# Macaron transformer block: quantised and gated feed-forward layers, two causal attentions

A Trainium2 kernel in raw Bass, and a series of changes to it. Each change is traced through the code, then its result is given.

The kernel keeps the residual `X` in SBUF and passes it through integer and gated feed-forward layers and two causal attention layers, with one instruction stream per engine. Outside attention, TensorE works in units that alternate between two four-bank halves of PSUM; it counts each on `pe_unit`, and ScalarE and VectorE count their reads on `act_unit` and `dve_unit`. In attention it fills a ring of three two-bank slots, counted on `ring_filled` and freed through `ring_act` and `ring_dve`, while banks 6 and 7 collect the weighted values. GpSimd presets constant slots and stages values and weights. Loads from the sync queue count on `w_in` or `x_in`, and the eleven loads that ScalarE issues count on `k_in`.

## The inputs

The reference program's inputs, by name, type and shape:

~~~text
L0_attn_X: float32 [2, 1024, 128]
L0_attn_W_KQV: float32 [384, 128]
L0_attn_W_O: float32 [128, 128]
L0_ffn_weight_q: int8 [128, 128]
L0_ffn_weight_scale: float32 [128]
L0_ffn_bias: float32 [128]
L1_attn_w_q: float32 [16, 64, 128]
L1_attn_w_k: float32 [16, 64, 128]
L1_attn_w_v: float32 [16, 64, 128]
L1_attn_w_o: float32 [1024, 128]
L1_ffn_w_gate: int32 [384, 128]
L1_ffn_w_up: int32 [384, 128]
L1_ffn_w_down: int32 [128, 384]
~~~

## The kernel

This version passes the check below. Parts that the changes do not touch are left out, as marked.

~~~python
from contextlib import ExitStack
import concourse.bass as bass
from concourse import mybir
ALU = mybir.AluOpType
ACT = mybir.ActivationFunctionType
AX = mybir.AxisListType
F32 = mybir.dt.float32
BF16 = mybir.dt.bfloat16
I32 = mybir.dt.int32
I64 = mybir.dt.int64
P = 128
B = 2
S = 1024
T = S // P
H = 16
D0 = P // H
D1 = 64
HID = 384
HC = HID // P
SLOTS = 8
GH = 4
G = B * H // GH
GB = H // GH
VW = 66
NP = H // 2
LN_EPS = 1e-5
Q_EPS = 1e-6
MAGIC = 1.5 * 2.0**23
SCALE0 = float(D0) ** -0.5
SCALE1 = float(D1) ** -0.5
W_SCALE = 1.0 / 127.0
RING = 3
Q_PARTS = (0, 0, 1, 1, 0, 2)
K_PARTS = (0, 1, 0, 1, 2, 0)
SHIFT_SLOT = 6
def plan_units():
    units = []
    def int_ffn(s):
        for b in range(B):
            units.append((("turn", s, b), "A"))
            units.append((("mm", s, b), "V"))
    def gated_ffn(s):
        for b in range(B):
            units.append((("turn", s, b), "A"))
            for c in range(HC):
                units.append((("up", s, b, c), "AV"))
            units.append((("mm", s, b), "V"))
# ... lines 48 to 63 left out
UNITS = plan_units()
UNIT_AT = {key: n for n, (key, _) in enumerate(UNITS)}
def filled(key):
    return UNIT_AT[key] + 1
def read_by(engine, n):
    return sum(engine in who for _, who in UNITS[: n + 1])
def grouped(widths):
    steps = []
    for t, w in widths:
        n = 1 if w > 512 else 2 if w > 256 else 4
        steps += [(t, j, n) for j in range(0, GH, n)]
    return steps
MAX_STEPS = grouped([(t, (t + 1) * P) for t in range(T)])
EXP_STEPS = grouped([(t, (T - t) * P) for t in range(T)])
# ... lines 78 to 106 left out
    def __init__(self, steps, times=1, after=None):
        self.steps, self.times = steps, times
        self.before = after
        self.n0 = after.n0 + after.times * len(after.steps) if after else 0
        self.c0 = {e: (after.c0[e] + after.times * after.reads(e)) if after else 0 for e in "AV"}
        assert self.n0 % RING == 0 and (times == 1 or len(steps) % RING == 0)
    def reads(self, e, upto=None):
        return sum(s[-1] == e for s in self.steps[:upto])
    def filled(self, k, i):
        return self.n0 + k + 1 + i * len(self.steps)
    def read(self, e, k, i):
        return self.c0[e] + self.reads(e, k + 1) + i * self.reads(e)
    def bank(self, k):
        return 2 * ((self.n0 + k) % RING)
# ... lines 121 to 133 left out
GROUP_FIRST = Turn(
# ... lines 135 to 138 left out
GROUP_LOOP = Turn(2 * group_steps(True, True, True, True), (G - 2) // 2, GROUP_FIRST)
GROUP_LAST = Turn(
    group_steps(True, True, True, False) + group_steps(True, False, False, False), 1, GROUP_LOOP
)
PROJECT = [("proj_q", 0, None, "A"), ("proj_k", 0, None, "V"), ("proj_v", 0, None, "V")]
def pair_turns():
    turns, after = [], GROUP_LAST
    for _ in range(B):
        first = Turn(PROJECT, 1, after)
        loop = Turn(2 * pair_steps(True), (NP - 2) // 2, first)
        last = Turn(pair_steps(True) + pair_steps(False), 1, loop)
        turns.append((first, loop, last))
        after = last
    return turns
PAIR_TURNS = pair_turns()
def macaron_block_kernel(nc, x, w_kqv, w_o0, w_int, w_scale, bias, w_q, w_k, w_v, w_o1, w_gate, w_up,
                         w_down, ident, ident_b, mask_q, mask_k, head_mask, rope_cos, rope_sin, out):
    ctx = ExitStack()
    with ctx:
        def sb(name, shape, dt=F32):
            return ctx.enter_context(nc.sbuf_tensor(name, shape, dt))
        def sem(name):
            return ctx.enter_context(nc.semaphore(name))
        X = sb("X", [P, B, T, P])
        work = sb("work", [P, 2, B, T, P])
        D = work[:, 0]
        W = work[:, 1]
        XQ = sb("XQ", [P, B, T, P], BF16)
        XQT = sb("XQT", [P, B, S], BF16)
        XT = sb("XT", [P, B, S])
        ffn_h = sb("ffn_h", [P, HC, S])
        big = sb("big", [P, 16384])
        Pr = sb("Pr", [P, 2, GH, S])
        ffn_g = Pr[:, 0, 2:4, :]
        V0 = sb("V0", [P, G, T, GH * D0])
        VS = sb("VS", [P, 2, T, GH, 32])
        OT = sb("OT", [P, S])
# ... lines 176 to 190 left out
        wd_s = sb("wd_s", [P, HC, P])
        id_s = sb("id_s", [P, P])
        idb_s = sb("idb_s", [P, P], BF16)
        mq_s = sb("mq_s", [P, P], BF16)
        mk_s = sb("mk_s", [P, P], BF16)
        hm_s = sb("hm_s", [P, 2])
        bigb = big[:, :].bitcast(BF16)
        Qs = bigb[:, 0:16384].rearrange("p (n t s c) -> p n t s c", n=B * NP, t=T, s=SLOTS)
        Ks = bigb[:, 16384:32768].rearrange("p (n t s c) -> p n t s c", n=B * NP, t=T, s=SLOTS)
        KT = work[:, :, :, :, :].rearrange("p w b t c -> p (w b t c)").bitcast(BF16).rearrange(
            "p (r h s) -> p r h s", r=2, h=GH)
        QT = ffn_h[:, 0].bitcast(BF16).rearrange("p (n s) -> p n s", n=2)
        QmT = ffn_h[:, 1].bitcast(BF16).rearrange("p (n s) -> p n s", n=2)
        Q1 = big[:, 0:4096].rearrange("p (r h s) -> p r h s", r=2, h=2)
        K1 = big[:, 4096:8192].rearrange("p (r h s) -> p r h s", r=2, h=2)
        YT = big[:, 8192:16384].rearrange("p (n s) -> p n s", n=NP)
        Pr1 = Pr[:, 0, 0:2, :]
        VA = Pr[:, 1, :, :].rearrange("p a s -> p (a s)")[:, 0:2 * T * 2 * VW].rearrange(
            "p (r t h c) -> p r t h c", r=2, t=T, h=2)
        Y1 = OT[:, :].rearrange("p (t c) -> p t c", t=T)
        ws1 = sb("ws1", [P, 2, 2, P])
        prf = Pr[:, :, :, :].rearrange("p r h s -> p (r h s)")
        cosT = prf[:, 0:2048].rearrange("p (t c) -> p t c", t=T)
        sinT = prf[:, 2048:4096].rearrange("p (t c) -> p t c", t=T)
        R = prf[:, 4096:5120].rearrange("p (t c) -> p t c", t=4)
        R2 = prf[:, 5120:6144].rearrange("p (t c) -> p t c", t=4)
        raw_gu = ffn_h[:, 0, 0:2 * HID].bitcast(I32).rearrange("p (a c) -> p a c", a=2)
        raw_int = ffn_h[:, 2, 0:2 * P].bitcast(I64)
        raw_d = ffn_h[:, 1, 0:HID].bitcast(I32).rearrange("p (a c) -> p a c", a=HC)
        ps = ctx.enter_context(nc.psum_tensor("ps", [P, 8, 512], F32))
        def banks(b, n):
            return ps[:, b:b + n, :].rearrange("p a c -> p (a c)")
        def ubank(key):
            return 4 * (UNIT_AT[key] % 2)
        x_in, w_in, k_in = sem("x_in"), sem("w_in"), sem("k_in")
        wprep = sem("wprep")
        centred, squared, var_ready, sd_ready = sem("centred"), sem("squared"), sem("var_ready"), sem("sd_ready")
        norm_ready = sem("norm_ready")
        pe_unit, act_unit, dve_unit = sem("pe_unit"), sem("act_unit"), sem("dve_unit")
        split_done, dups_done, slots_set = sem("split_done"), sem("dups_done"), sem("slots_set")
        ring_filled, ring_act, ring_dve = sem("ring_filled"), sem("ring_act"), sem("ring_dve")
        ring_read = {"A": ring_act, "V": ring_dve}
        shift_ready, acts_laid = sem("shift_ready"), sem("acts_laid")
        v_staged, vs_set = sem("v_staged"), sem("vs_set")
        pv0, acc0_saved = sem("pv0"), sem("acc0_saved")
        pv1, acc1_saved = sem("pv1"), sem("acc1_saved")
        rows_set, q_cleared, w_staged = sem("rows_set"), sem("q_cleared"), sem("w_staged")
        dve_step = sem("dve_step")
        pe_gate = sem("pe_gate")
        out_done = sem("out_done")
        block = ctx.enter_context(nc.Block())
        x_v = x.rearrange("(b t p) c -> p b t c", b=B, t=T)
        o_v = out.rearrange("(b t p) c -> p b t c", b=B, t=T)
        @block.sync
        def _(sp):
            for b in range(B):
                sp.dma_start(X[:, b], x_v[:, b]).then_inc(x_in, 16)
            sp.dma_start(wkqv_s[:], w_kqv).then_inc(w_in, 16)
            sp.dma_start(wo0_s[:], w_o0).then_inc(w_in, 16)
            sp.dma_start(cosT, rope_cos).then_inc(w_in, 16)
            sp.dma_start(sinT, rope_sin).then_inc(w_in, 16)
            for n, w in enumerate((w_q, w_k, w_v)):
                sp.dma_start(wqkv1[:, n, :], w).then_inc(w_in, 16)
            sp.dma_start(wo1_s[:], w_o1.rearrange("(n p) c -> p n c", p=P)).then_inc(w_in, 16)
            for b in range(B):
                sp.wait_ge(dve_unit, read_by("V", UNIT_AT[("mm", 5, b)]))
                sp.dma_start(o_v[:, b], X[:, b]).then_inc(out_done, 16)
            sp.wait_ge(out_done, 16 * B)
        W_LOADS = 8
        FREE = 2
        @block.gpsimd
        def _(pool):
            g = nc.gpsimd
            g.memset(Qs[:, :, :, 6:8, :].rearrange("p n t s c -> p (n t) (s c)"), 0.0)
            g.memset(Ks[:, :, :, 6:8, :].rearrange("p n t s c -> p (n t) (s c)"), 0.0).then_inc(slots_set, 1)
            g.memset(VS[:], 0.0).then_inc(vs_set, 1)
            pool.wait_ge(slots_set, 1)
            g.memset(Ks[:, :, :, SHIFT_SLOT, :].rearrange("p n t (h d) -> p (n t) h d", h=2)[:, :, :, 0:3],
                     1.0).then_inc(slots_set, 1)
            pool.wait_ge(vs_set, 1)
            g.memset(VS[:, :, :, :, D0:D0 + 1].rearrange("p r t h c -> p (r t h) c"), 1.0).then_inc(vs_set, 1)
            def stage_values(group, r):
                g.tensor_copy(VS[:, r, :, :, 0:D0],
                              V0[:, group].rearrange("p t (h d) -> p t h d", h=GH)).then_inc(v_staged, 1)
            pool.wait_ge(vs_set, 2)
            pool.wait_ge(act_unit, read_by("A", UNIT_AT[("qkv", B - 1, 1)]))
            stage_values(0, 0)
            stage_values(1, 1)
            with pool.Fori(1, G // 2) as i:
                for r in range(2):
                    pool.wait_ge(pv0, T * (2 * i + r - 1) + FREE)
                    stage_values(2 * i + r, r)
            pool.wait_ge(ring_filled, GROUP_LAST.filled(len(GROUP_LAST.steps) - 1, 0))
            g.memset(Q1[D1:P, 0], 0.0).then_inc(q_cleared, 1)
            g.memset(Q1[D1:P, 1], 0.0).then_inc(q_cleared, 1)
            g.memset(K1[D1:P], 0.0).then_inc(rows_set, 1)
            pool.wait_ge(rows_set, 1)
            g.memset(K1[D1:D1 + 1], 1.0).then_inc(rows_set, 1)
            pool.wait_ge(pv0, T * G + FREE)
            pool.wait_ge(rows_set, 2)
            g.memset(VA[:, :, :, :, D1:D1 + 1].rearrange("p r t h c -> p (r t h) c"), 1.0).then_inc(rows_set, 1)
            def stage_weights(pair, r):
                g.tensor_copy(ws1[:, r], wqkv1[:, 0:2, bass.ds(pair * P, P)]).then_inc(w_staged, 1)
            def weights_of(turn, k, i, pair, r):
                pool.wait_ge(ring_filled, turn.filled(k, i))
                stage_weights(pair, r)
            n = len(pair_steps(True))
            proj_k = [k for k, s in enumerate(pair_steps(True)) if s[0] == "proj_k"][0]
            for b, (first, loop, last) in enumerate(PAIR_TURNS):
                if b == 0:
                    stage_weights(0, 0)
                else:
                    weights_of(PAIR_TURNS[b - 1][2], proj_k, 0, 0, 0)
                stage_weights(1, 1)
                with pool.Fori(0, loop.times) as i:
                    for r in range(2):
                        weights_of(loop, r * n, i, 2 * i + 2 + r, r)
        @block.scalar
        def _(act):
            a = nc.scalar
            for n, (dst, src) in enumerate(((raw_int, w_int), (wsc_s[:], w_scale), (bias_s[:], bias),
                                            (id_s[:], ident), (idb_s[:], ident_b), (mq_s[:], mask_q),
                                            (mk_s[:], mask_k), (hm_s[:], head_mask),
                                            (raw_gu[:, 0, :], w_gate), (raw_gu[:, 1, :], w_up),
                                            (raw_d, w_down.rearrange("(n p) c -> p n c", p=P)))):
                act.dma_start(dst, src).then_inc(k_in, 16)
            def unit(key):
                act.wait_ge(pe_unit, filled(key))
            def ln_square(s, b):
                act.wait_ge(centred, B * s + b + 1)
                a.activation(W[:, b], D[:, b], ACT.Square).then_inc(squared, 1)
            def ln_root(s, b):
                act.wait_ge(var_ready, B * s + b + 1)
                a.activation(stats[:, 3, b, :], stats[:, 2, b, :], ACT.Sqrt).then_inc(sd_ready, 1)
            def turned(s, b, dst, bf=False):
                key = ("turn", s, b)
                unit(key)
                src = banks(ubank(key), 1).bitcast(BF16) if bf else banks(ubank(key), 2)
                a.activation(dst, src, ACT.Copy).then_inc(act_unit, 1)
            def norm(s):
                for b in range(B):
                    ln_square(s, b)
                for b in range(B):
                    ln_root(s, b)
            def gated(s):
                norm(s)
                for b in range(B):
                    turned(s, b, XT[:, b])
                    for c in range(HC):
                        key = ("up", s, b, c)
                        unit(key)
                        last = ("up", s, b, c - 2) if c >= 2 else ("up", s, b - 1, c + 1) if b else None
                        if last:
                            act.wait_ge(dve_unit, read_by("V", UNIT_AT[last]))
                        a.activation(ffn_g[:, c % 2 if b == 0 else (c + 1) % 2], banks(ubank(key), 2),
                                     ACT.Silu).then_inc(act_unit, 1)
# ... lines 347 to 350 left out
            for b in range(B):
                turned(1, b, XT[:, b])
                for half in range(2):
# ... lines 354 to 357 left out
                    a.activation(V0[:, b * GB:(b + 1) * GB, t0:t0 + 4, :].rearrange("p g t c -> p t g c"),
                                 src.rearrange("p t (g c) -> p t g c", g=GB), ACT.Copy).then_inc(act_unit, 1)
                    act.wait_ge(split_done, 2 * b + half + 1)
                    for stack, parts in ((Qs, Q_PARTS), (Ks, K_PARTS)):
                        for slot, part in enumerate(parts):
# ... lines 363 to 367 left out
            def group_turn(turn, i, g0):
                base, par = g0
                done = 0
                for k, (kind, ahead, arg, reader) in enumerate(turn.steps):
                    if kind == "heads":
                        done += 1
                        continue
                    if reader != "A":
                        continue
                    slot = banks(turn.bank(k), 2)
                    r = (par + done + ahead) % 2
                    if kind == "k":
                        act.wait_ge(ring_filled, turn.filled(k, i))
                        src = slot.bitcast(BF16).rearrange("p (n s) -> p n s", n=2)
                        for hh in range(2):
                            ins = a.activation(KT[:, r, hh::2, :], src, ACT.Copy, scale=hm_s[:, hh:hh + 1])
                        ins.then_inc(ring_act, 1)
                    if kind == "exp":
                        t, j, n = arg
                        w = (T - t) * P
                        if j == 0:
                            act.wait_ge(pv0, T * (base + done) + t + 1)
                        act.wait_ge(ring_filled, turn.filled(k, i))
                        src = slot.rearrange("p (n c) -> p n c", n=n)[:, :, 0:w]
                        a.activation(Pr[:, t % 2, j:j + n, 0:w], src, ACT.Exp, scale=SCALE0).then_inc(ring_act, 1)
                        if t == T - 1:
                            act.wait_ge(pv0, T * (base + done + 1) + FREE)
                            a.activation(OT[:], banks(6, 2), ACT.Copy).then_inc(acc0_saved, 1)
            act.wait_ge(k_in, 16 * 11)
            group_turn(GROUP_FIRST, 0, (0, 0))
            with act.Fori(0, GROUP_LOOP.times) as i:
                group_turn(GROUP_LOOP, i, (2 * i, 0))
            group_turn(GROUP_LAST, 0, (G - 2, 0))
            act.wait_ge(ring_dve, GROUP_LAST.read("V", len(GROUP_LAST.steps) - 1, 0))
            for b in range(B):
                a.activation(D[:, b].rearrange("p t (g c) -> p t g c", g=GB),
                             acts[:, b * GB:(b + 1) * GB].rearrange("p g t c -> p t g c"), ACT.Copy).then_inc(acts_laid, 1)
            for b in range(B):
                key = ("acts", b)
                unit(key)
                a.activation(XT[:, b], banks(ubank(key), 2), ACT.Copy).then_inc(act_unit, 1)
# ... lines 409 to 415 left out
            def pair_turn(turn, i, pair, first_pair, par=0):
                done = 0
                for k, (kind, h, t, reader) in enumerate(turn.steps):
                    here = (par + done) % 2
                    if reader == "A":
                        act.wait_ge(ring_filled, turn.filled(k, i))
                        slot = banks(turn.bank(k), 2)
                        if kind == "proj_q":
# ... lines 424 to 428 left out
                        if kind == "exp":
                            w = (T - t) * P
                            act.wait_ge(pv1, T * (2 * (pair + first_pair + done) + h) + t + 1)
                            a.activation(Pr1[:, t % 2, 0:w], slot[:, 0:w], ACT.Exp, scale=SCALE1).then_inc(ring_act, 1)
                    if kind == "yT" and h == 1:
                        done += 1
            for b, (first, loop, last) in enumerate(PAIR_TURNS):
                if b == 0:
                    act.wait_ge(rows_set, 3)
                pair_turn(first, 0, 0, b * NP, 1)
                with act.Fori(0, loop.times) as i:
# ... lines 440 to 443 left out
        def _(dve):
            v = nc.vector
            steps = [0, None, 0]
            def link(ins):
                ins.then_inc(dve_step, 1)
                steps[0] += 1
                dve.wait_ge(dve_step, steps[0] if steps[1] is None else steps[0] + steps[1] * steps[2])
            def small(ap):
                return ap.unsqueeze(2).to_broadcast([P, T, P])
            v.sem_inc(pv0, FREE)
            v.sem_inc(pv1, FREE)
            dve.wait_ge(x_in, 16 * B)
            def centre(s, b):
                link(v.reduce_sum(stats[:, 0, b, :], X[:, b], AX.X))
                link(v.tensor_scalar(stats[:, 1, b, :], stats[:, 0, b, :], 1.0 / P, None, ALU.mult))
                v.tensor_tensor(D[:, b], X[:, b], small(stats[:, 1, b, :]), ALU.subtract).then_inc(centred, 1)
            def variance(s, b):
                dve.wait_ge(squared, B * s + b + 1)
                link(v.reduce_sum(stats[:, 0, b, :], W[:, b], AX.X))
                v.tensor_scalar(stats[:, 2, b, :], stats[:, 0, b, :], 1.0 / P, LN_EPS, ALU.mult,
                                ALU.add).then_inc(var_ready, 1)
            def normalise(s, b):
                dve.wait_ge(sd_ready, B * s + b + 1)
                r, t, var = stats[:, 4, b, :], stats[:, 5, b, :], stats[:, 2, b, :]
                link(v.reciprocal(r, stats[:, 3, b, :]))
                link(v.tensor_tensor(t, r, r, ALU.mult))
                link(v.tensor_tensor(t, t, var, ALU.mult))
                link(v.tensor_scalar(t, t, -0.5, 1.5, ALU.mult, ALU.add))
                link(v.tensor_tensor(r, r, t, ALU.mult))
                return v.tensor_tensor(D[:, b], D[:, b], small(r), ALU.mult)
# ... lines 474 to 484 left out
            def int_ffn(s):
                norm(s, False)
                for b in range(B):
                    amax, xs, inv = stats[:, 6, b, :], stats[:, 7, b, :], stats[:, 8, b, :]
                    link(v.tensor_reduce(amax, D[:, b], AX.X, ALU.max, apply_absolute_value=True))
                    link(v.tensor_scalar(xs, amax, Q_EPS, 1.0 / 127.0, ALU.max, ALU.mult))
                    link(v.reciprocal(inv, xs))
                    link(v.tensor_tensor(W[:, b], D[:, b], small(inv), ALU.mult))
                    link(v.tensor_scalar(W[:, b], W[:, b], MAGIC, MAGIC, ALU.add, ALU.subtract))
                    v.tensor_scalar(XQ[:, b], W[:, b], 127.0, -128.0, ALU.min, ALU.max).then_inc(norm_ready, 1)
                for b in range(B):
                    key = ("mm", s, b)
                    dve.wait_ge(pe_unit, filled(key))
                    acc = banks(ubank(key), 2).rearrange("p (t c) -> p t c", t=T)
                    for t in range(T):
                        ins = v.scalar_tensor_tensor(W[:, b, t], acc[:, t], stats[:, 7, b, t:t + 1], wsc_s[:],
                                                     ALU.mult, ALU.mult)
                    ins.then_inc(dve_unit, 1)
                    dve.wait_ge(dve_unit, read_by("V", UNIT_AT[key]))
                    link(v.tensor_tensor(W[:, b], W[:, b], bias_s[:].unsqueeze(1).to_broadcast([P, T, P]), ALU.add))
                    link(v.tensor_tensor(X[:, b], X[:, b], W[:, b], ALU.add))
            def add_to_x(key, b, factor):
                dve.wait_ge(pe_unit, filled(key))
                acc = banks(ubank(key), 2).rearrange("p (t c) -> p t c", t=T)
                v.scalar_tensor_tensor(X[:, b], acc, factor, X[:, b], ALU.mult, ALU.add).then_inc(dve_unit, 1)
                dve.wait_ge(dve_unit, read_by("V", UNIT_AT[key]))
            def gated(s):
                norm(s)
                for b in range(B):
                    for c in range(HC):
                        key = ("up", s, b, c)
                        dve.wait_ge(act_unit, read_by("A", UNIT_AT[key]))
                        dve.wait_ge(pe_unit, filled(key))
                        v.tensor_tensor(ffn_h[:, c], ffn_g[:, c % 2 if b == 0 else (c + 1) % 2],
                                        banks(ubank(key) + 2, 2), ALU.mult).then_inc(dve_unit, 1)
                    add_to_x(("mm", s, b), b, 0.5)
            dve.wait_ge(k_in, 16 * 11)
            v.tensor_copy(wint_s[:], raw_int.bitcast(I32).rearrange("p (c two) -> p c two", two=2)[:, :, 0]).then_inc(wprep, 1)
            link(v.tensor_scalar(wsc_s[:], wsc_s[:], 0.5, None, ALU.mult))
            link(v.tensor_scalar(bias_s[:], bias_s[:], 0.5, None, ALU.mult))
            v.tensor_scalar(wg_s[:], raw_gu, W_SCALE, None, ALU.mult).then_inc(wprep, 1)
            link(v.tensor_scalar(wd_s[:], raw_d, W_SCALE, None, ALU.mult))
            int_ffn(0)
            norm(1)
            dve.wait_ge(w_in, 16 * W_LOADS)
            for b in range(B):
                for half in range(2):
                    key = ("qkv", b, half)
                    dve.wait_ge(pe_unit, filled(key))
                    dve.wait_ge(act_unit, read_by("A", UNIT_AT[key]))
                    t0 = 4 * half
                    kq = ps[:, ubank(key):ubank(key) + 4, 0:2 * P]
# ... lines 537 to 541 left out
                    v.tensor_tensor(r2[:, :, :, 1], pairs[:, :, :, 0], sp[:, :, :, 1], ALU.mult).then_inc(dve_unit, 1)
                    dve.wait_ge(dve_unit, read_by("V", UNIT_AT[key]))
                    link(v.tensor_tensor(R, R, R2, ALU.add))
                    for n, (stack, parts) in enumerate(((Ks, K_PARTS), (Qs, Q_PARTS))):
# ... lines 546 to 554 left out
            def group_turn(turn, i, base, next_group):
                done = 0
                for k, (kind, ahead, arg, reader) in enumerate(turn.steps):
                    if reader != "V":
                        continue
                    dve.wait_ge(ring_filled, turn.filled(k, i))
                    slot = banks(turn.bank(k), 2)
                    if kind == "max":
                        t, j, n = arg
                        src = slot.rearrange("p (n c) -> p n c", n=n)[:, :, 0:(t + 1) * P]
                        v.tensor_reduce(mx0[:, t, j:j + n], src, AX.X, ALU.max, negate=True).then_inc(ring_dve, 1)
                        if (t, j + n) == (T - 1, GH):
                            dve.wait_ge(ring_dve, turn.read("V", k, i))
                            view = Qs[:, bass.ds(2 * (next_group + done), 2), :, SHIFT_SLOT, :]
                            view = view.rearrange("p a t (h d) -> p a t h d", h=2)
                            by_pair = [m.rearrange("p t (a h) -> p a t h", a=2) for m in (mx0[:], mr0[:, 0], mr0[:, 1])]
                            link(v.tensor_copy(view[:, :, :, :, 0], by_pair[0]))
                            link(v.tensor_tensor(by_pair[1], by_pair[0], view[:, :, :, :, 0], ALU.subtract))
                            link(v.tensor_copy(view[:, :, :, :, 1], by_pair[1]))
                            link(v.tensor_tensor(by_pair[2], by_pair[1], view[:, :, :, :, 1], ALU.subtract))
                            v.tensor_copy(view[:, :, :, :, 2], by_pair[2]).then_inc(shift_ready, 1)
                    if kind in ("q", "shifted_q"):
                        dst = QT if kind == "q" else QmT
                        v.tensor_copy(dst[:], slot.bitcast(BF16).rearrange("p (n s) -> p n s", n=2)).then_inc(ring_dve, 1)
                    if kind == "heads":
                        src = slot.rearrange("p (t h c) -> p t h c", t=T, h=GH)
                        link(v.reciprocal(rs0[:], src[:, :, :, D0]))
                        v.tensor_tensor(acts[:, base + done].rearrange("p t (h d) -> p t h d", h=GH),
                                        src[:, :, :, 0:D0], rs0[:].unsqueeze(3).to_broadcast([P, T, GH, D0]),
                                        ALU.mult).then_inc(ring_dve, 1)
                        done += 1
            def looped(times, links, body):
                start = steps[0]
                with dve.Fori(0, times) as i:
                    steps[1:] = [i, links]
                    body(i)
                assert steps[0] == start + links, (steps[0] - start, links)
                steps[:] = [start + links * times, None, 0]
# ... lines 593 to 600 left out
            def pair_turn(turn, i, pair, first_pair, par=0):
                done = 0
                def weighted(h):
                    n = 2 * (first_pair + pair + done) + h
                    dve.wait_ge(pv1, T * (n + 1) + FREE)
                    acc = ps[:, 6:8, 0:4 * VW].rearrange("p a (t c) -> p a t c", t=4)
                    rs = rs1[:, h].rearrange("p (a t) -> p a t", a=2)
# ... lines 608 to 611 left out
                for k, (kind, h, t, reader) in enumerate(turn.steps):
# ... lines 613 to 618 left out
                    if reader == "V":
                        dve.wait_ge(ring_filled, turn.filled(k, i))
                        slot = banks(turn.bank(k), 2)
                        nxt = (here + 1) % 2
# ... lines 623 to 636 left out
            for b, (first, loop, last) in enumerate(PAIR_TURNS):
                if b == 0:
                    dve.wait_ge(rows_set, 3)
                pair_turn(first, 0, 0, b * NP, 1)
                looped(loop.times, 4, lambda i: pair_turn(loop, i, 2 * i, b * NP))
# ... lines 642 to 645 left out
        def _(pe):
# ... lines 647 to 657 left out
            def turn_half(key, src, ident_ap, bf=False, ring=None):
                b0 = unit(key, ring)
                for t in range(T):
                    if bf:
                        dst = banks(b0, 1).bitcast(BF16)[:, t * P:(t + 1) * P]
                    else:
                        dst = banks(b0, 2)[:, t * P:(t + 1) * P]
                    ins = te.transpose(dst, src(t), ident_ap)
                ins.then_inc(pe_unit, 1)
            def int_ffn(s):
                for b in range(B):
                    pe.wait_ge(norm_ready, B * s + b + 1)
                    turn_half(("turn", s, b), lambda t: XQ[:, b, t], idb_s[:], True)
                    key = ("mm", s, b)
                    b0 = unit(key)
                    pe.wait_ge(act_unit, read_by("A", UNIT_AT[("turn", s, b)]))
                    for t in range(T):
                        ins = te.matmul(banks(b0, 2)[:, t * P:(t + 1) * P], XQT[:, b, t * P:(t + 1) * P],
                                        wint_s[:], start=True, stop=True)
                    ins.then_inc(pe_unit, 1)
            def gated(s):
                for b in range(B):
                    pe.wait_ge(norm_ready, B * s + b + 1)
                    turn_half(("turn", s, b), lambda t: D[:, b, t], id_s[:])
                    for c in range(HC):
                        key = ("up", s, b, c)
                        b0 = unit(key)
                        pe.wait_ge(act_unit, read_by("A", UNIT_AT[("turn", s, b)]))
                        for m in range(2):
                            for n in range(2):
                                ins = te.matmul(ps[:, b0 + 2 * m + n], wg_s[:, m, c * P:(c + 1) * P],
                                                XT[:, b, 512 * n:512 * n + 512], start=True, stop=True)
                        ins.then_inc(pe_unit, 1)
                    key = ("mm", s, b)
                    b0 = unit(key)
                    pe.wait_ge(dve_unit, read_by("V", UNIT_AT[("up", s, b, HC - 1)]))
                    for t in range(T):
                        for c in range(HC):
                            ins = te.matmul(banks(b0, 2)[:, t * P:(t + 1) * P], ffn_h[:, c, t * P:(t + 1) * P],
                                            wd_s[:, c], start=c == 0, stop=c == HC - 1)
                    ins.then_inc(pe_unit, 1)
            pe.wait_ge(k_in, 16 * 11)
            pe.wait_ge(wprep, 2)
            int_ffn(0)
            pe.wait_ge(w_in, 16 * W_LOADS)
            for b in range(B):
                pe.wait_ge(norm_ready, B * 1 + b + 1)
                turn_half(("turn", 1, b), lambda t: D[:, b, t], id_s[:])
                for half in range(2):
                    key = ("qkv", b, half)
                    b0 = unit(key)
                    pe.wait_ge(act_unit, read_by("A", UNIT_AT[("turn", 1, b)]))
                    for q in range(4):
                        t = 4 * half + q
                        ins = te.matmul(ps[:, b0 + q, 0:3 * P], XT[:, b, t * P:(t + 1) * P], wkqv_s[:],
                                        start=True, stop=True)
                    ins.then_inc(pe_unit, 1)
            def free_slot(turn, k, i):
                f = turn.freed(k, i)
                if f:
                    pe.wait_ge(ring_read[f[0]], f[1])
                return banks(turn.bank(k), 2)
            def scores(slot, off, lhsT, rhs, w, mask, mask_at):
                for c in range(0, w, 512):
                    n = min(512, w - c)
                    diag = c <= mask_at < c + n
                    ins = te.matmul(slot[:, off + c:off + c + n], lhsT, rhs[:, c:c + n], start=True, stop=not diag)
                    if diag:
                        ins = te.matmul(slot[:, off + mask_at:off + mask_at + P], idb_s[:], mask[:],
                                        start=False, stop=True)
                return ins
            def group_turn(turn, i, base, par):
                done = 0
                waiting = None
                def weigh(t, read):
# ... lines 733 to 738 left out
                    for bank in range(2):
# ... lines 740 to 742 left out
                        for j in range(GH):
                            ins = te.matmul(ps[32 * j:32 * j + 32, 6 + bank, a0 - 512 * bank:512],
                                            VS[:, (par + done) % 2, t, j], Pr[:, t % 2, j, a0 - q0:a1 - q0],
                                            start=t == 0, stop=t == 4 * bank + 3, tile_position=(0, 32 * j))
                    ins.then_inc(pv0, 1)
                for k, (kind, ahead, arg, reader) in enumerate(turn.steps):
# ... lines 749 to 767 left out
                    slot = free_slot(turn, k, i)
                    if kind == "max":
                        t, j, n = arg
                        for q in range(n):
                            ins = scores(slot, q * (1024 // n), QT[:, (j + q) // 2, t * P:(t + 1) * P],
                                         KT[:, r, j + q], (t + 1) * P, mq_s, t * P)
                    if kind == "exp":
                        t, j, n = arg
                        for q in range(n):
                            ins = scores(slot, q * (1024 // n), KT[:, r, j + q, t * P:(t + 1) * P],
                                         QmT[:, (j + q) // 2, t * P:], (T - t) * P, mk_s, 0)
                    if kind in ("k", "q", "shifted_q"):
                        te.sem_inc(pe_gate, 1)
                        src = Ks if kind == "k" else Qs
                        dst = slot.bitcast(BF16)
                        for pair in range(2):
                            for t in range(T):
                                c = pair * S + t * P
                                rows = src[:, bass.ds(2 * g + pair, 1), t].rearrange("p n s c -> p (n s c)")
                                ins = te.transpose(dst[:, c:c + P], rows, idb_s[:])
                    if kind == "heads":
                        for t in range(T):
                            ins = te.transpose(slot[:, t * P:(t + 1) * P], OT[:, t * P:(t + 1) * P], id_s[:])
                    ins.then_inc(ring_filled, 1)
                    nxt = turn.steps[k + 1][0] if k + 1 < len(turn.steps) else None
# ... lines 793 to 806 left out
            pe.wait_ge(dups_done, 2 * B)
            pe.wait_ge(slots_set, 2)
            group_turn(GROUP_FIRST, 0, 0, 0)
            with pe.Fori(0, GROUP_LOOP.times) as i:
                group_turn(GROUP_LOOP, i, 2 * i, 0)
            group_turn(GROUP_LAST, 0, G - 2, 0)
            for b in range(B):
                pe.wait_ge(acts_laid, b + 1)
                turn_half(("acts", b), lambda t: D[:, b, t], id_s[:], ring=GROUP_LAST)
                key = ("mm", 1, b)
                b0 = unit(key)
                pe.wait_ge(act_unit, read_by("A", UNIT_AT[("acts", b)]))
                for t in range(T):
                    ins = te.matmul(banks(b0, 2)[:, t * P:(t + 1) * P], XT[:, b, t * P:(t + 1) * P], wo0_s[:],
                                    start=True, stop=True)
                ins.then_inc(pe_unit, 1)
# ... lines 823 to 827 left out
            def pair_turn(turn, i, pair, first_pair, b, par=0):
# ... lines 829 to 840 left out
                def read_before(e, k, kinds):
                    last = [q for q in range(k) if turn.steps[q][0] in kinds]
                    if last:
                        pe.wait_ge(ring_read[e], turn.read(e, last[-1], i))
                    else:
                        pe.wait_ge(ring_read[e], turn.c0[e] + i * turn.reads(e))
                for k, (kind, h, t, reader) in enumerate(turn.steps):
# ... lines 848 to 877 left out
                    if kind == "proj_v":
                        cols = (pair + done + 1) * P if turn.steps is not PROJECT else 0
                        for q in range(T):
                            ins = te.matmul(slot[:, q * P:(q + 1) * P], XT[:, b, q * P:(q + 1) * P],
                                            wqkv1[:, 2, bass.ds(cols, P)], start=True, stop=True)
                    if kind == "yT":
                        for q in range(4):
                            ins = te.transpose(slot[:, q * P:(q + 1) * P], Y1[:, 4 * h + q], id_s[:])
                    ins.then_inc(ring_filled, 1)
                    after = turn.steps[k + 1][0] if k + 1 < len(turn.steps) else None
# ... lines 888 to 897 left out
            for b, (first, loop, last) in enumerate(PAIR_TURNS):
# ... lines 899 to 906 left out
                with pe.Fori(0, loop.times) as i:
                    pair_turn(loop, i, 2 * i, b * NP, b)
                pair_turn(last, 0, NP - 2, b * NP, b)
                key = ("mm", 4, b)
                b0 = unit(key, last)
                for t in range(T):
                    for n in range(NP):
                        ins = te.matmul(banks(b0, 2)[:, t * P:(t + 1) * P], YT[:, n, t * P:(t + 1) * P],
                                        wo1_s[:, n], start=n == 0, stop=n == NP - 1)
                ins.then_inc(pe_unit, 1)
            gated(5)
def _constants():
    import ml_dtypes
    import numpy as np
    bf16 = ml_dtypes.bfloat16
    eye = np.eye(P, dtype=np.float32)
    row, col = np.arange(P)[:, None], np.arange(P)[None, :]
    inv_freq = np.float32(1.0) / np.float32(10000.0) ** (np.arange(0, D0, 2, dtype=np.float32) / np.float32(D0))
    ang = np.arange(S, dtype=np.float32)[:, None] * inv_freq[None, :]
    cos = np.tile(np.repeat(np.cos(ang), 2, axis=1), (1, 2 * H))
    sin = np.repeat(np.sin(ang), 2, axis=1)
    sin[:, 0::2] *= -1
    sin = np.tile(sin, (1, 2 * H))
    by_tile = lambda a: np.ascontiguousarray(a.reshape(T, P, -1).transpose(1, 0, 2)).astype(np.float32)
    hh = (np.arange(P) // D0) % 2
    return {
        "ident": eye,
        "ident_b": eye.astype(bf16),
        "mask_q": np.where(col > row, np.float32(-1e30), np.float32(0)).astype(bf16),
        "mask_k": np.where(col < row, np.float32(-1e30), np.float32(0)).astype(bf16),
        "head_mask": np.stack([hh == 0, hh == 1], axis=1).astype(np.float32),
        "rope_cos": by_tile(cos),
        "rope_sin": by_tile(sin),
    }
def kernel(L0_attn_X, L0_attn_W_KQV, L0_attn_W_O, L0_ffn_weight_q, L0_ffn_weight_scale, L0_ffn_bias,
           L1_attn_w_q, L1_attn_w_k, L1_attn_w_v, L1_attn_w_o, L1_ffn_w_gate, L1_ffn_w_up, L1_ffn_w_down):
    import numpy as np
    import concourse.bacc as bacc
    from concourse.bass_utils import run_bass_kernel_spmd
    def lay(a):
        return np.ascontiguousarray(a)
    arrays = {
        "x": lay(L0_attn_X).reshape(B * S, P),
        "w_kqv": lay(np.asarray(L0_attn_W_KQV).T),
        "w_o0": lay(np.asarray(L0_attn_W_O).T),
        "w_int": lay(np.asarray(L0_ffn_weight_q).T).astype(np.int64),
        "w_scale": lay(np.broadcast_to(np.asarray(L0_ffn_weight_scale), (P, P))),
        "bias": lay(np.broadcast_to(np.asarray(L0_ffn_bias), (P, P))),
        "w_q": lay(np.asarray(L1_attn_w_q).reshape(H * D1, P).T),
        "w_k": lay(np.asarray(L1_attn_w_k).reshape(H * D1, P).T),
        "w_v": lay(np.asarray(L1_attn_w_v).reshape(H * D1, P).T),
        "w_o1": lay(L1_attn_w_o),
        "w_gate": lay(np.asarray(L1_ffn_w_gate).T),
        "w_up": lay(np.asarray(L1_ffn_w_up).T),
        "w_down": lay(np.asarray(L1_ffn_w_down).T),
    }
    arrays.update(_constants())
    nc = bacc.Bacc("TRN2", target_bir_lowering=False, num_devices=1)
    args = [nc.dram_tensor(f"in_{n}_dram", a.shape, mybir.dt.from_np(a.dtype), kind="ExternalInput").ap()
            for n, a in arrays.items()]
    args.append(nc.dram_tensor("out_0_dram", (B * S, P), F32, kind="ExternalOutput").ap())
# ... lines 968 to 971 left out
~~~

## The check

Each version is built for the chip and then run in the instruction-level simulator with its race detector on. The run must end, and the outputs must be finite and agree with the reference within bounds. A version can fail by a data race (a PSUM bank conflict among them), a semaphore race, a deadlock, NaN or inf, wrong values, a read of memory that it has not written, or a refusal by the build. The simulator fills memory that was never written with NaN and refuses most reads of bytes that still belong to an earlier tile.

## Change 1, to the kernel above

~~~diff
--- before.py
+++ after.py
@@ -393,7 +393,7 @@
                         if t == T - 1:
                             act.wait_ge(pv0, T * (base + done + 1) + FREE)
                             a.activation(OT[:], banks(6, 2), ACT.Copy).then_inc(acc0_saved, 1)
-            act.wait_ge(k_in, 16 * 11)
+            act.wait_ge(k_in, 16 * 10)
             group_turn(GROUP_FIRST, 0, (0, 0))
             with act.Fori(0, GROUP_LOOP.times) as i:
                 group_turn(GROUP_LOOP, i, (2 * i, 0))
~~~

ScalarE's wait on k_in before GROUP_FIRST drops from 16 * 11 to 16 * 10, while eleven loads still increment it. Two things are to be checked: whether the load of hm_s is ordered before ScalarE's first use of it in group_turn by some chain of waits, and whether every increment of k_in has landed by the time ScalarE reaches this wait.

`hm_s` is read in the "k" steps of ScalarE's `group_turn`, as `scale=hm_s[:, hh:hh + 1]`. Its load is one of eleven that add 16 each, 176 in all. TensorE executes `pe.wait_ge(k_in, 16 * 11)`, which only all eleven loads together can meet. Behind it TensorE runs `turn_half(("turn", 1, b), ...)`, which ends in `ins.then_inc(pe_unit, 1)`.

Before `group_turn`, ScalarE runs `turned(1, b, XT[:, b])`, whose `unit(key)` is `act.wait_ge(pe_unit, filled(key))`. `filled` is the unit's index plus one and each unit adds one, so that wait needs the turn unit's own increment. The chain is load, `k_in` at 176, TensorE's turn, `pe_unit`, ScalarE. `hm_s` has landed before its first use.

The same chain covers the changed wait. When ScalarE comes to `act.wait_ge(k_in, 16 * 10)`, the count already stands at 176 and none of the eleven loads is in flight. The 160 is met by a settled count, so no choice between sets of loads exists and the order is unchanged.

Verdict: it passes the check.

Result: the version passed the check.

## Change 2, on top of change 1

~~~diff
--- before.py
+++ after.py
@@ -152,7 +152,7 @@
     return turns
 PAIR_TURNS = pair_turns()
 def macaron_block_kernel(nc, x, w_kqv, w_o0, w_int, w_scale, bias, w_q, w_k, w_v, w_o1, w_gate, w_up,
-                         w_down, ident, ident_b, mask_q, mask_k, head_mask, rope_cos, rope_sin, out):
+                         w_down, ident, mask_q, mask_k, head_mask, rope_cos, rope_sin, out):
     ctx = ExitStack()
     with ctx:
         def sb(name, shape, dt=F32):
@@ -215,6 +215,7 @@
         R = prf[:, 4096:5120].rearrange("p (t c) -> p t c", t=4)
         R2 = prf[:, 5120:6144].rearrange("p (t c) -> p t c", t=4)
         raw_gu = ffn_h[:, 0, 0:2 * HID].bitcast(I32).rearrange("p (a c) -> p a c", a=2)
+        raw_masks = ffn_h[:, 2, 2 * P:4 * P].rearrange("p (a c) -> p a c", a=2)
         raw_int = ffn_h[:, 2, 0:2 * P].bitcast(I64)
         raw_d = ffn_h[:, 1, 0:HID].bitcast(I32).rearrange("p (a c) -> p a c", a=HC)
         ps = ctx.enter_context(nc.psum_tensor("ps", [P, 8, 512], F32))
@@ -309,8 +310,8 @@
         def _(act):
             a = nc.scalar
             for n, (dst, src) in enumerate(((raw_int, w_int), (wsc_s[:], w_scale), (bias_s[:], bias),
-                                            (id_s[:], ident), (idb_s[:], ident_b), (mq_s[:], mask_q),
-                                            (mk_s[:], mask_k), (hm_s[:], head_mask),
+                                            (id_s[:], ident), (raw_masks[:, 0], mask_q),
+                                            (raw_masks[:, 1], mask_k), (hm_s[:], head_mask),
                                             (raw_gu[:, 0, :], w_gate), (raw_gu[:, 1, :], w_up),
                                             (raw_d, w_down.rearrange("(n p) c -> p n c", p=P)))):
                 act.dma_start(dst, src).then_inc(k_in, 16)
@@ -518,7 +519,10 @@
                         v.tensor_tensor(ffn_h[:, c], ffn_g[:, c % 2 if b == 0 else (c + 1) % 2],
                                         banks(ubank(key) + 2, 2), ALU.mult).then_inc(dve_unit, 1)
                     add_to_x(("mm", s, b), b, 0.5)
-            dve.wait_ge(k_in, 16 * 11)
+            dve.wait_ge(k_in, 16 * 10)
+            v.tensor_copy(idb_s[:], id_s[:])
+            v.tensor_copy(mq_s[:], raw_masks[:, 0])
+            v.tensor_copy(mk_s[:], raw_masks[:, 1])
             v.tensor_copy(wint_s[:], raw_int.bitcast(I32).rearrange("p (c two) -> p c two", two=2)[:, :, 0]).then_inc(wprep, 1)
             link(v.tensor_scalar(wsc_s[:], wsc_s[:], 0.5, None, ALU.mult))
             link(v.tensor_scalar(bias_s[:], bias_s[:], 0.5, None, ALU.mult))
@@ -696,7 +700,7 @@
                             ins = te.matmul(banks(b0, 2)[:, t * P:(t + 1) * P], ffn_h[:, c, t * P:(t + 1) * P],
                                             wd_s[:, c], start=c == 0, stop=c == HC - 1)
                     ins.then_inc(pe_unit, 1)
-            pe.wait_ge(k_in, 16 * 11)
+            pe.wait_ge(k_in, 16 * 10)
             pe.wait_ge(wprep, 2)
             int_ffn(0)
             pe.wait_ge(w_in, 16 * W_LOADS)
@@ -916,9 +920,7 @@
                 ins.then_inc(pe_unit, 1)
             gated(5)
 def _constants():
-    import ml_dtypes
     import numpy as np
-    bf16 = ml_dtypes.bfloat16
     eye = np.eye(P, dtype=np.float32)
     row, col = np.arange(P)[:, None], np.arange(P)[None, :]
     inv_freq = np.float32(1.0) / np.float32(10000.0) ** (np.arange(0, D0, 2, dtype=np.float32) / np.float32(D0))
@@ -931,9 +933,8 @@
     hh = (np.arange(P) // D0) % 2
     return {
         "ident": eye,
-        "ident_b": eye.astype(bf16),
-        "mask_q": np.where(col > row, np.float32(-1e30), np.float32(0)).astype(bf16),
-        "mask_k": np.where(col < row, np.float32(-1e30), np.float32(0)).astype(bf16),
+        "mask_q": np.where(col > row, np.float32(-1e30), np.float32(0)),
+        "mask_k": np.where(col < row, np.float32(-1e30), np.float32(0)),
         "head_mask": np.stack([hh == 0, hh == 1], axis=1).astype(np.float32),
         "rope_cos": by_tile(cos),
         "rope_sin": by_tile(sin),
~~~

The masks now arrive as float32 in raw_masks, VectorE casts them and id_s into mq_s, mk_s and idb_s, the ident_b load goes, and the k_in waits of VectorE and TensorE become 16 * 10. Two things are to be checked: whether TensorE's wait on wprep covers the three casts, and whether raw_masks shares no bytes of ffn_h with data live until the casts have read it.

The casts into `idb_s`, `mq_s` and `mk_s` follow `dve.wait_ge(k_in, 16 * 10)`, and the ten loads add exactly 160, so their sources have landed. After them come the copy into `wint_s` (`wprep` 1), two `link` operations that wait for completion, and the scaling into `wg_s` (`wprep` 2). The Trainium skill's page "PSUM — Partial Sum Buffer" calls VectorE's queue strict FIFO and says that an increment attached to an engine instruction fires on its completion; here the second increment sits on a VectorE compute instruction behind the last cast. TensorE passes `k_in` at 160, then `pe.wait_ge(wprep, 2)`, before `int_ffn(0)` first uses `idb_s`. The casts are covered.

`raw_masks` is `ffn_h[:, 2, 2 * P:4 * P]`, float32 columns 256 to 511 of row 2. `raw_int` takes columns 0 to 255 of that row, `raw_gu` lies in row 0 and `raw_d` in row 1. `QT` and `QmT` use rows 0 and 1. VectorE's own `ffn_h[:, c]` writes in `gated` come after the casts, behind completion waits. Nothing live shares the masks' bytes.

Verdict: it passes the check.

Result: the version passed the check.

## Change 3, to the kernel above

~~~diff
--- before.py
+++ after.py
@@ -696,7 +696,7 @@
                             ins = te.matmul(banks(b0, 2)[:, t * P:(t + 1) * P], ffn_h[:, c, t * P:(t + 1) * P],
                                             wd_s[:, c], start=c == 0, stop=c == HC - 1)
                     ins.then_inc(pe_unit, 1)
-            pe.wait_ge(k_in, 16 * 11)
+            pe.wait_ge(k_in, 16 * 10)
             pe.wait_ge(wprep, 2)
             int_ffn(0)
             pe.wait_ge(w_in, 16 * W_LOADS)
~~~

TensorE's first wait on k_in drops from 16 * 11 to 16 * 10, while eleven loads still increment it and the wait on wprep stays. Two things are to be checked: whether the wait on wprep orders the loads of id_s, idb_s, mq_s and mk_s before TensorE reads them, and whether passing k_in at 16 * 10 with a load possibly in flight is free of a semaphore race.

VectorE executes `dve.wait_ge(k_in, 16 * 11)` before the copy into `wint_s` and the scaling into `wg_s`, which carry the two increments of `wprep`. The 176 needs all eleven loads. TensorE waits for `wprep` at 2 before `int_ffn(0)`, so `id_s`, `idb_s`, `mq_s` and `mk_s` have landed before TensorE reads any of them. The data order holds.

The wait on `k_in` comes before the one on `wprep`, so nothing from VectorE orders it behind the loads. ScalarE issues the eleven loads in one loop with no wait between them, each adding 16. "DMA: Bandwidth & Descriptors" in the Trainium skill states that completion is not FIFO per issuing engine. The count of 160 can therefore come from the ten loads `raw_int` to `raw_gu[:, 1, :]`, with `raw_d` in flight, or from the ten `wsc_s` to `raw_d`, with `raw_int` in flight.

A wait that different sets of increments can meet is a semaphore race under the check. A chip would not be harmed, because the `wprep` wait still guards TensorE's reads of the loaded data.

Verdict: it fails with a semaphore race.

Result: the version failed with a semaphore race.

~~~text
SemaphoreRace: PE (I-3227) waits for semaphore $102 k_in >= 160, which can be met by Activation (I-203) (incremented it to 16), Activation (I-204) (incremented it to 32), Activation (I-205) (incremented it to 48), Activation (I-206) (incremented it to 64), Activation (I-207) (incremented it to 80), Activation (I-208) (incremented it to 96), Activation (I-209) (incremented it to 112), Activation (I-210) (incremented it to 128), Activation (I-211) (incremented it to 144), Activation (I-212) (incremented it to 160) and also by Activation (I-204) (incremented it to 32), Activation (I-205) (incremented it to 48), Activation (I-206) (incremented it to 64), Activation (I-207) (incremented it to 80), Activation (I-208) (incremented it to 96), Activation (I-209) (incremented it to 112), Activation (I-210) (incremented it to 128), Activation (I-211) (incremented it to 144), Activation (I-212) (incremented it to 160), Activation (I-213) (incremented it to 176): on hardware the wait may pass after either.
~~~
